# A change to a kernel

A Trainium2 kernel in Tile for eight cores. Each change is traced through the code before it is run; then its result is given, and at the end why.

## The inputs

From the reference program:

~~~python
kernel_name = 'mk_seq_preln_d1_jaxref_r8_f33dcc'
~~~

The reference program's inputs, by name, type and shape, before any split over the cores:

~~~text
L0_attn_X: bfloat16 [1, 2048, 256]
L0_attn_ln_g: bfloat16 [256]
L0_attn_ln_b: bfloat16 [256]
L0_attn_Wq: bfloat16 [256, 256]
L0_attn_bq: bfloat16 [256]
L0_attn_Wk: bfloat16 [256, 256]
L0_attn_bk: bfloat16 [256]
L0_attn_Wv: bfloat16 [256, 256]
L0_attn_bv: bfloat16 [256]
L0_attn_Wo: bfloat16 [256, 256]
L0_attn_bo: bfloat16 [256]
L0_ffn_SU_ug: bfloat16 [256]
L0_ffn_SU_dp: bfloat16 [1024]
L0_ffn_Wscale_ug: bfloat16 [2048]
L0_ffn_Wscale_dp: bfloat16 [256]
L0_ffn_W_up: bfloat16 [1024, 256]
L0_ffn_W_gate: bfloat16 [1024, 256]
L0_ffn_W_down: bfloat16 [256, 1024]
~~~

## The kernel

This version passes the check below.

~~~python
import itertools
import numpy as np
import ml_dtypes
import concourse.bass as bass
from concourse import mybir
dt = mybir.dt
AF = mybir.ActivationFunctionType
ALU = mybir.AluOpType
AX = mybir.AxisListType
BF, F32, I32 = dt.bfloat16, dt.float32, dt.int32
G = [list(range(8))]
NEG = -1.0e9
EPS = 1e-5
MARGIN = 280.0
KEYS = 64
LMAX = 1e30
def _had(n):
    h = np.array([[1.0]], np.float32)
    while h.shape[0] < n:
        h = np.block([[h, h], [h, -h]])
    return h
def _blk(a):
    return a.reshape(2, 128, 256).transpose(1, 0, 2).reshape(128, 512)
_CW = {}
NC0 = 128 * 3 + 36
def _consts():
    p = np.arange(128)
    tri = np.where(p[:, None] > p[None, :], NEG, 0.0)
    sel = np.zeros((128, 2, 17), np.float32)
    hm = np.zeros((128, 2), np.float32)
    for h in range(2):
        hm[32 * h:32 * h + 32, h] = 1.0
        for r in range(17):
            sel[32 * h + r, h, r] = 1.0
    parts = [
        ("ident", np.eye(128)),
        ("tri", tri),
        ("maskq", np.concatenate([tri.T[:, 0:64]] * 2, 1)),
        ("sel", sel.reshape(128, 34)),
        ("hm", hm),
        ("H", _blk(_had(256) / 16.0)),
        ("Hp", _had(128)),
        ("Hn", -_had(128)),
    ]
    off = 0
    for n, a in parts:
        _CW[n] = (off, off + a.shape[1])
        off += a.shape[1]
    return np.concatenate([a for _, a in parts], 1).astype(np.float32).astype(ml_dtypes.bfloat16)
def input_shard_spec():
    ax = ("core_a", "core_b", "hbm")
    return {
        "L0_attn_Wq": (None, ax),
        "L0_attn_Wk": (None, ax),
        "L0_attn_Wv": (None, ax),
        "L0_attn_bq": (ax,),
        "L0_attn_bk": (ax,),
        "L0_attn_bv": (ax,),
        "L0_ffn_W_up": (ax, None),
        "L0_ffn_W_gate": (ax, None),
        "L0_ffn_W_down": (ax, None),
        "L0_ffn_Wscale_dp": (ax,),
    }
def kernel(tc, ins, outs):
    nc = tc.nc
    V, A, T, P, SY = nc.vector, nc.scalar, nc.tensor, nc.gpsimd, nc.sync
    I = {k.split("_", 1)[1]: v for k, v in ins.items()}
    out = outs[0]
    cdram = nc.inline_tensor(_consts(), name="consts")
    ncw = cdram.shape[1]
    eng = mybir.EngineType
    with (
        tc.tile_pool(name="sb", bufs=1) as sb,
        tc.tile_pool(name="wk", bufs=2) as wk,
        tc.tile_pool(name="pp", bufs=4) as pp,
        tc.tile_pool(name="psS", bufs=2, space=bass.MemoryType.PSUM) as psS,
        tc.tile_pool(name="psA", bufs=1, space=bass.MemoryType.PSUM) as psA,
        tc.tile_pool(name="psM", bufs=3, space=bass.MemoryType.PSUM) as psM,
    ):
        def m(shape, d, name):
            return psM.tile(shape, d, name=name, tag="m")
        def cc(n, a=None, b=None):
            o, e = _CW[n]
            return cst[:, o + (a or 0): (e if b is None else o + b)]
        def gather(dst, src):
            with tc.collective(replica_groups=G, shared_outs=[dst], sems=1) as cl:
                (r,) = cl.sems
                inc = cl.remote_dma_broadcast_einops(dst, src, remote_sem=r, repeat="R p f -> S p R f")
                cl.wait_inc(r, inc, acquire=[dst])
        pid = SY.partition_id()
        xs = sb.tile([128, 2, 256], BF, name="xs")
        xr = I["attn_X"][0].rearrange("(c r j) d -> r c j d", c=4, r=8)
        for t in range(2):
            SY.dma_start(xs[:, t, :], xr[bass.ds(pid, 1), 2 * t:2 * t + 2].rearrange("r c j d -> (r c) j d"))
        cst = sb.tile([128, ncw], BF, name="cst")
        A.dma_start(cst[:, 0:NC0], cdram[:, 0:NC0])
        wraw = sb.tile([128, 3, 2, 32], BF, name="wraw")
        for i, n in enumerate("qkv"):
            A.dma_start(wraw[:, i], I[f"attn_W{n}"].rearrange("(k p) c -> p k c", p=128))
        gb = sb.tile([128, 2, 2], BF, name="gb")
        A.dma_start(gb[:, 0, :], I["attn_ln_g"].rearrange("(k p) -> p k", p=128))
        A.dma_start(gb[:, 1, :], I["attn_ln_b"].rearrange("(k p) -> p k", p=128))
        braw = sb.tile([1, 3, 32], BF, name="braw")
        for i, n in enumerate("qkv"):
            SY.dma_start(braw[:, i, :], I[f"attn_b{n}"].rearrange("(o c) -> o c", o=1))
        SY.dma_start(cst[:, NC0:ncw], cdram[:, NC0:ncw])
        wsu = sb.tile([128, 2, 1], BF, name="wsu")
        wn = sb.tile([128, 2, 256], BF, name="wn")
        wsd = sb.tile([32, 1], BF, name="wsd")
        wd = sb.tile([32, 1024], BF, name="wd")
        su = sb.tile([128, 2], BF, name="su")
        sd = sb.tile([128, 8], BF, name="sd")
        x4 = sb.tile([64, 4, 256], BF, name="x4")
        bob = sb.tile([64, 256], BF, name="bob")
        wo = sb.tile([128, 2, 256], BF, name="wo")
        SY.dma_start(wsu[:], I["ffn_Wscale_ug"].rearrange("(g r p) -> p g r", g=2, r=8)[:, :, bass.ds(pid, 1)])
        SY.dma_start(wn[:, 0, :], I["ffn_W_up"][:, :])
        SY.dma_start(wn[:, 1, :], I["ffn_W_gate"][:, :])
        SY.dma_start(su[:], I["ffn_SU_ug"].rearrange("(k p) -> p k", p=128))
        SY.dma_start(wd[:], I["ffn_W_down"][:, :])
        SY.dma_start(wsd[:], I["ffn_Wscale_dp"].rearrange("(p o) -> p o", o=1))
        SY.dma_start(sd[:], I["ffn_SU_dp"].rearrange("(k p) -> p k", p=128))
        SY.dma_start(bob[:], I["attn_bo"].rearrange("(o d) -> o d", o=1).to_broadcast([64, 256]))
        SY.dma_start(x4[:].unsqueeze(1), xr[bass.ds(pid, 1)].rearrange("r c j d -> j r c d"))
        SY.dma_start(wo[:], I["attn_Wo"].rearrange("(k p) d -> p k d", p=128))
        wqk = sb.tile([128, 2, 2, 128], BF, name="wqk")
        brow = sb.tile([1, 2, 128], BF, name="brow")
        onesr = sb.tile([1, 128], BF, name="onesr")
        onec = sb.tile([64, 1], BF, name="onec")
        gbf = sb.tile([128, 2, 2], F32, name="gbf")
        bcol = sb.tile([128, 4], F32, name="bcol")
        hmf = sb.tile([128, 2], F32, name="hmf")
        bvb = sb.tile([128, 32], F32, name="bvb")
        nb = sb.tile([128, 2, 256], BF, name="nb")
        xnT = sb.tile([128, 2, 2, 2, 64], BF, name="xnT")
        xa = [sb.tile([128, 8, 2, 64], BF, name=f"xa{c}") for c in range(2)]
        xa23 = sb.tile([128, 8, 2, 2, 64], BF, name="xa23")
        mhalf = sb.tile([128, 1], F32, name="mhalf")
        qT = [sb.tile([128, 512], BF, name=f"qT{c}") for c in range(4)]
        kT = [sb.tile([128, 512], BF, name=f"kT{c}") for c in range(4)]
        va = [sb.tile([128, 4, 2, 32], BF, name=f"va{c}") for c in range(4)]
        cm = [sb.tile([128, 4, 128], BF, name=f"cm{c}") for c in range(4)]
        kz = sb.tile([128, 2, KEYS], BF, name="kz")
        xb = sb.tile([64, 4, 256], F32, name="xb")
        flg = sb.tile([64, 4, 16], F32, name="flg")
        acc_sb = [sb.tile([64, 512], BF, name=f"acc{c}") for c in range(4)]
        ans = [sb.tile([64, 8, 32], BF, name=f"an{c}") for c in range(4)]
        rcv = [sb.tile([64, 8, 32], BF, name=f"rcv{c}") for c in range(4)]
        flall = sb.tile([64, 8, 2], BF, name="flall")
        wall = sb.tile([128, 8, 768], BF, name="wall")
        oall = [sb.tile([64, 8, 256], BF, name=f"oall{c}") for c in range(4)]
        def tok(c, k):
            return xa[c][:, :, k, :] if c < 2 else xa23[:, :, c - 2, k, :]
        def clear(c):
            P.memset(va[c][:], 0.0)
            P.memset(va[c][:, :, :, 16:17], 1.0)
            P.memset(cm[c][:], 0.0)
        mvs = [sb.tile([128, 2], F32, name=f"mv{t}") for t in range(2)]
        rss = [sb.tile([128, 1], F32, name=f"rs{t}") for t in range(2)]
        def stats(t):
            st = wk.tile([128, 6], F32, name="st")
            V.bn_stats(st[:], xs[:, t, :])
            V.bn_aggr(mvs[t][:], st[:])
            ve = wk.tile([128, 1], F32, name="ve")
            V.tensor_scalar(ve[:], mvs[t][:, 1:2], 1.0 + EPS, EPS * EPS, ALU.mult, ALU.add)
            P.tensor_tensor(rss[t][:], ve[:], mhalf[:], ALU.pow)
        def own(t):
            V.tensor_scalar(nb[:, t, :], xs[:, t, :], mvs[t][:, 0:1], rss[t][:], ALU.subtract, ALU.mult)
            pt = m([128, 2, 2, 64], BF, "pt")
            for k in range(2):
                T.transpose(pt[:, k].rearrange("p c n -> p (c n)"), nb[:, t, 128 * k:128 * k + 128], cc("ident"))
            for k in range(2):
                V.tensor_scalar(xnT[:, t, :, k, :], pt[:, k], gbf[:, 0, k:k + 1], gbf[:, 1, k:k + 1], ALU.mult, ALU.add)
            if t == 0:
                for c in range(2):
                    gather(xa[c][:].rearrange("p R k n -> p R (k n)"), xnT[:, 0, c].rearrange("p k n -> p (k n)"))
            else:
                gather(xa23[:].rearrange("p R c k n -> p R (c k n)"), xnT[:, 1].rearrange("p c k n -> p (c k n)"))
        def biases():
            pb_ = m([128, 34], F32, "pbias")
            for i in range(2):
                T.matmul(pb_[:, i:i + 1], lhsT=brow[:, i, :], rhs=onesr[:, 0:1], start=True, stop=True)
            T.matmul(pb_[:, 2:34], lhsT=onesr[:], rhs=braw[:, 2, :], start=True, stop=True)
            V.tensor_copy(bcol[:, 0:2], pb_[:, 0:2])
            V.tensor_copy(hmf[:], cc("hm"))
            V.tensor_scalar(bcol[:, 2:4], hmf[:], pb_[:, 1:2], None, ALU.mult)
            V.tensor_copy(bvb[:], pb_[:, 2:34])
        def proj_mm(c):
            pq = m([128, 512], F32, "pq")
            for k in range(2):
                T.matmul(pq[:], lhsT=wqk[:, 0, k, :], rhs=tok(c, k), start=k == 0, stop=k == 1)
            pk = m([128, 512], F32, "pk")
            for k in range(2):
                T.matmul(pk[:], lhsT=wqk[:, 1, k, :], rhs=tok(c, k), start=k == 0, stop=k == 1)
            return pq, pk
        def proj_evac(c, ps):
            pq, pk = ps
            V.tensor_scalar(qT[c][:], pq[:], bcol[:, 0:1], None, ALU.add)
            if c == 0:
                for h in range(2):
                    A.activation(kz[:, h], pk[:, 0:KEYS], AF.Identity, bias=bcol[:, 2 + h:3 + h], scale=hmf[:, h:h + 1])
                A.activation(kT[c][:], pk[:], AF.Identity, bias=bcol[:, 1:2])
            else:
                V.tensor_scalar(kT[c][:], pk[:], bcol[:, 1:2], None, ALU.add)
        def proj_max(c):
            mx = wk.tile([128, 4, 2], F32, name="mx")
            pm = m([128, 4, 2, KEYS], F32, "pm")
            for j in range(4):
                first = c == 0 and j == 0
                T.matmul(pm[:, j], lhsT=qT[c][:, 128 * j:128 * j + 128], rhs=kz[:], start=True, stop=not first)
                if first:
                    T.matmul(pm[:, j].rearrange("p h n -> p (h n)"), lhsT=cc("ident"), rhs=cc("maskq"), start=False, stop=True)
            V.tensor_reduce(mx[:], pm[:], axis=AX.X, op=ALU.max)
            V.tensor_scalar(cm[c][:, :, 0:64].rearrange("p j (h r) -> p j h r", h=2)[:, :, :, 16], mx[:], -1.0, -MARGIN,
                            ALU.mult, ALU.add)
        def proj_shift(c):
            ps = m([128, 4, 128], F32, "ps")
            for j in range(4):
                T.matmul(ps[:, j, :], lhsT=cm[c][:, j, :], rhs=cc("ident"), start=True, stop=True)
            V.tensor_tensor(qT[c][:], ps[:].rearrange("p j n -> p (j n)"), qT[c][:], ALU.add)
        def project(c):
            ps = proj_mm(c)
            proj_evac(c, ps)
            yield
            yield
            proj_max(c)
            yield
            proj_shift(c)
            yield
            yield from values(c)
        def values(c):
            pv = m([128, 4, 32], F32, "pv")
            for j in range(4):
                for e in range(2):
                    po = pv[64 * e:64 * e + 64, j, :]
                    for k in range(2):
                        T.matmul(po, lhsT=tok(c, k)[:, 2 * j + e, :],
                                 rhs=wraw[:, 2, k, :], start=k == 0, stop=k == 1)
            V.tensor_tensor(va[c][:, :, :, 0:16], pv[:].rearrange("p j (h r) -> p j h r", h=2),
                            bvb[:].rearrange("p (h r) -> p h r", h=2).unsqueeze(1).to_broadcast([128, 4, 2, 16]), ALU.add)
            yield
        accs, Ss, prs = {}, {}, {}
        def span(c, kb):
            return max(0, 128 * (kb - 4 * c))
        def scores(c, kb):
            kc, kj, q0, diag = kb // 4, kb % 4, span(c, kb), kb >= 4 * c
            S = Ss[c, kb] = psS.tile([128, 2, 512], F32, name="S", tag="S")
            if diag:
                for h in range(2):
                    T.matmul(S[:, h, q0:q0 + 128], lhsT=cc("ident"), rhs=cc("tri"), start=True, stop=True)
                for h in range(2):
                    p = slice(32 * h, 32 * h + 32)
                    T.matmul(S[:, h, q0:q0 + 128], lhsT=kT[kc][p, 128 * kj:128 * kj + 128], rhs=qT[c][p, q0:q0 + 128],
                             start=False, stop=True, skip_group_check=True)
                q0 += 128
            if q0 < 512:
                for h in range(2):
                    p = slice(32 * h, 32 * h + 32)
                    T.matmul(S[:, h, q0:512], lhsT=kT[kc][p, 128 * kj:128 * kj + 128], rhs=qT[c][p, q0:512],
                             start=True, stop=True, skip_group_check=True)
        def exps(c, kb):
            q0 = span(c, kb)
            pr = prs[c, kb] = pp.tile([128, 2, 512], BF, name="pr")
            A.activation(pr[:, :, q0:512], Ss.pop((c, kb))[:, :, q0:512], AF.Exp, scale=0.25)
        def av(c, kb):
            kc, kj, q0, nkb = kb // 4, kb % 4, span(c, kb), 4 * c + 4
            if kb == 0:
                accs[c] = psA.tile([128, 512], F32, name="acc", tag="acc")
            pr = prs.pop((c, kb))
            for h in range(2):
                T.matmul(accs[c][32 * h:32 * h + 32, q0:512], lhsT=va[kc][:, kj, h, :], rhs=pr[:, h, q0:512],
                         start=kb == 0, stop=kb == nkb - 1, tile_position=(0, 32 * h))
            if kb == nkb - 1:
                if c < 3:
                    V.tensor_copy(acc_sb[c][:], accs[c][0:64, :])
                else:
                    V.tensor_copy(acc_sb[c][:, 0:256], accs[c][0:64, 0:256])
                    A.copy(acc_sb[c][:, 256:512], accs[c][0:64, 256:512])
        def fin(c):
            pf = m([64, 8, 2, 17], F32, "pf")
            for s in range(8):
                T.matmul(pf[:, s].rearrange("p h r -> p (h r)"), lhsT=acc_sb[c][:, 64 * s:64 * s + 64], rhs=cc("sel")[0:64],
                         start=True, stop=True)
            rl = wk.tile([64, 8, 2], F32, name="rl")
            V.reciprocal(rl[:], pf[:, :, :, 16])
            V.tensor_tensor(ans[c][:].rearrange("p s (h r) -> p s h r", h=2), pf[:, :, :, 0:16],
                            rl[:].unsqueeze(3).to_broadcast([64, 8, 2, 16]), ALU.mult)
            V.tensor_scalar(flg[:, c].rearrange("p (s h) -> p s h", s=8), pf[:, :, :, 16], LMAX, None, ALU.is_le)
            with tc.collective(replica_groups=G, shared_outs=[rcv[c][:]], sems=1) as cl:
                (r,) = cl.sems
                inc = cl.remote_dma_broadcast_einops(rcv[c][:], ans[c][:], remote_sem=r, rearrange="R p S f -> S p R f")
                cl.wait_inc(r, inc, acquire=[rcv[c][:]])
            if c == 3:
                fl = wk.tile([64, 2], BF, name="fl")
                V.tensor_reduce(fl[:, 0:1], flg[:].rearrange("p c s -> p (c s)"), axis=AX.X, op=ALU.min)
                V.tensor_copy(fl[:, 1:2], fl[:, 0:1])
                gather(flall[:], fl[:])
            yield
        def prep():
            wsuf = sb.tile([128, 2, 1], F32, name="wsuf")
            suf = sb.tile([128, 2], F32, name="suf")
            wdf = sb.tile([32, 1], F32, name="wdf")
            wsc = sb.tile([128, 2, 256], BF, name="wsc")
            wds = sb.tile([32, 1024], BF, name="wds")
            P.tensor_copy(wsuf[:], wsu[:])
            P.tensor_copy(suf[:], su[:])
            P.tensor_scalar(wdf[:], wsd[:], 1.0 / 64, 1.0, ALU.mult, ALU.mult)
            for g in range(2):
                P.tensor_scalar(wsc[:, g, :], wn[:, g, :], wsuf[:, g, :], 1.0, ALU.mult, ALU.mult)
            P.tensor_scalar(wds[:], wd[:], wdf[:], 1.0, ALU.mult, ALU.mult)
            P.tensor_tensor(xb[:], x4[:], bob[:].unsqueeze(1).to_broadcast([64, 4, 256]), ALU.add)
            mine = sb.tile([128, 768], BF, name="mine")
            yield
            pw = m([128, 2, 2, 128], BF, "pw")
            for k in range(2):
                for g in range(2):
                    T.transpose(pw[:, k, g, :], wsc[:, g, 128 * k:128 * k + 128], cc("ident"))
            wT = sb.tile([128, 2, 256], BF, name="wT")
            V.tensor_copy(wT[:], pw[:].rearrange("p k g n -> p k (g n)"))
            yield
            pd = m([128, 8, 32], BF, "pd")
            for j in range(8):
                T.transpose(pd[:, j, :], wds[:, 128 * j:128 * j + 128], cc("ident")[0:32, 0:32])
            wdt = sb.tile([128, 8, 32], BF, name="wdt")
            V.tensor_copy(wdt[:], pd[:])
            yield
            ph1 = m([128, 2, 256], F32, "ph1")
            for k in range(2):
                for j in range(2):
                    T.matmul(ph1[:, k, :], lhsT=cc("H", 256 * j + 128 * k, 256 * j + 128 * k + 128), rhs=wT[:, j, :],
                             start=j == 0, stop=j == 1)
            for k in range(2):
                V.tensor_scalar(mine[:, 256 * k:256 * k + 256], ph1[:, k, :], suf[:, k:k + 1], None, ALU.mult)
            yield
            ph = m([128, 8, 32], F32, "ph")
            h8 = _had(8)
            for i in range(8):
                for j in range(8):
                    T.matmul(ph[:, i, :], lhsT=cc("Hp" if h8[i, j] > 0 else "Hn"), rhs=wdt[:, j, :],
                             start=j == 0, stop=j == 7)
                if i % 2:
                    yield
            V.tensor_tensor(mine[:, 512:768].rearrange("p (i o) -> p i o", i=8), ph[:],
                            sd[:].unsqueeze(2).to_broadcast([128, 8, 32]), ALU.mult)
            gather(wall[:], mine[:])
        def tail(c):
            pa = m([128, 2, 64], BF, "pa")
            for k in range(2):
                T.transpose(pa[:, k, :], rcv[c][:, 4 * k:4 * k + 4, :].rearrange("p r f -> p (r f)"), cc("ident")[0:64, 0:64])
            aT = wk.tile([128, 2, 64], BF, name="aT")
            V.tensor_copy(aT[:], pa[:])
            yield
            px = m([64, 256], F32, "px")
            for k in range(2):
                T.matmul(px[:], lhsT=aT[:, k, :], rhs=wo[:, k, :], start=k == 0, stop=k == 1)
            x2 = wk.tile([64, 256], F32, name="x2")
            V.tensor_tensor(x2[:], px[:], xb[:, c, :], ALU.add)
            st = wk.tile([64, 6], F32, name="st2")
            V.bn_stats(st[:], x2[:])
            mv = wk.tile([64, 2], F32, name="mv2")
            V.bn_aggr(mv[:], st[:])
            ve = wk.tile([64, 1], F32, name="ve2")
            V.tensor_scalar(ve[:], mv[:, 1:2], EPS, None, ALU.add)
            rs = wk.tile([64, 1], F32, name="rs2")
            P.tensor_tensor(rs[:], ve[:], mhalf[0:64, :], ALU.pow)
            yield
            yield
            n = wk.tile([64, 256], BF, name="n")
            V.tensor_scalar(n[:], x2[:], mv[:, 0:1], rs[:], ALU.subtract, ALU.mult)
            yield
            pn = m([128, 2, 64], BF, "pn")
            for k in range(2):
                T.transpose(pn[:, k, :], n[:, 128 * k:128 * k + 128], cc("ident")[0:64, 0:64])
            u = wk.tile([128, 2, 64], BF, name="u")
            V.tensor_copy(u[:], pn[:])
            yield
            pg = m([128, 8, 64], F32, "pg")
            for i in range(8):
                for k in range(2):
                    T.matmul(pg[:, i, :], lhsT=wall[:, i, 256 * k + 128:256 * k + 256], rhs=u[:, k, :], start=k == 0, stop=k == 1)
            yield
            th = wk.tile([128, 8, 64], F32, name="th")
            A.activation(th[:], pg[:], AF.Tanh, scale=0.5)
            pup = m([128, 8, 64], F32, "pup")
            for i in range(8):
                for k in range(2):
                    T.matmul(pup[:, i, :], lhsT=wall[:, i, 256 * k:256 * k + 128], rhs=u[:, k, :], start=k == 0, stop=k == 1)
            z1 = wk.tile([128, 8, 64], F32, name="z1")
            V.scalar_tensor_tensor(z1[:], th[:], 1.0, pg[:], ALU.add, ALU.mult)
            yield
            z = wk.tile([128, 8, 64], BF, name="z")
            V.tensor_tensor(z[:], z1[:], pup[:], ALU.mult)
            yield
            po = m([64, 256], F32, "po")
            for i in range(8):
                T.matmul(po[:], lhsT=z[:, i, :], rhs=wall[:, :, 512 + 32 * i:544 + 32 * i], start=i == 0, stop=i == 7)
            os_ = wk.tile([64, 256], BF, name="os")
            V.tensor_tensor(os_[:], po[:], x2[:], ALU.add)
            gather(oall[c][:], os_[:])
            SY.dma_start(out[0, 512 * c:512 * c + 512].rearrange("(r j) d -> j r d", r=8), oall[c][:])
            yield
        def run(*gs):
            for _ in itertools.chain(*gs):
                pass
        warm = sb.tile([128, 512], BF, name="warm")
        def heat(n):
            if n:
                w = psA.tile([128, 512], F32, name="heat", tag="acc")
                for _ in range(n):
                    T.matmul(w[:], lhsT=warm[:, 0:128], rhs=warm[:], start=True, stop=True)
        with tc.manual_schedule(engines={eng.PE, eng.Activation, eng.DVE, eng.Pool}):
            V.memset(warm[:], 0.0)
            P.memset(mhalf[:], -0.5)
            P.memset(brow[:], 0.0)
            P.memset(brow[:, 1, 0:64].rearrange("o (g r) -> o g r", r=32)[:, :, 16:17], 1.0)
            P.memset(onesr[:], 1.0)
            P.memset(onec[:], 1.0)
            P.memset(wqk[:], 0.0)
            clear(0)
            heat(10)
            stats(0)
            for i in range(2):
                A.copy(wqk[:, i, :, 0:64].rearrange("p k (h r) -> p k h r", h=2)[:, :, :, 0:16],
                       wraw[:, i].rearrange("p k (h r) -> p k h r", h=2))
            V.tensor_copy(gbf[:], gb[:])
            own(0)
            stats(1)
            for i in range(2):
                P.tensor_copy(brow[:, i, 0:64].rearrange("o (h r) -> o h r", h=2)[:, :, 0:16],
                              braw[:, i, :].rearrange("o (h r) -> o h r", h=2))
            biases()
            own(1)
            clear(1)
            heat(3)
            a0 = proj_mm(0)
            proj_evac(0, a0)
            run(values(0))
            heat(3)
            proj_max(0)
            a1 = proj_mm(1)
            heat(2)
            proj_shift(0)
            proj_evac(1, a1)
            clear(2)
            clear(3)
            heat(2)
            steps = [(c, kb) for c in range(4) for kb in range(4 * c + 4)]
            fill = {n: [] for n in range(len(steps))}
            def put(g, *at):
                for n in at:
                    fill[n].append(g)
            def each(f, *a):
                f(*a)
                yield
            put(each(proj_max, 1), 0)
            put(each(proj_shift, 1), 1)
            put(values(1), 2)
            put(prep(), 2, 3, 4, 5, 6, 7, 8, 9, 10, 11)
            put(fin(0), 6)
            put(project(2), 5, 6, 7, 9, 10)
            put(tail(0), *range(11, 23))
            put(fin(1), 15)
            put(project(3), 16, 17, 18, 20, 21)
            put(tail(1), *range(21, 34))
            put(fin(2), 27)
            put(tail(2), *range(31, 40))
            scores(*steps[0])
            for n, (c, kb) in enumerate(steps):
                for g in fill[n]:
                    next(g, None)
                if n + 1 < len(steps):
                    scores(*steps[n + 1])
                exps(c, kb)
                if n:
                    av(*steps[n - 1])
            av(*steps[-1])
            run(*[g for n in fill for g in fill[n]], fin(3), tail(3))
~~~

## The check

Each version is built for the chip and then run in the instruction-level simulator with its race detector on. The run must end, and the outputs must be finite and agree with the reference within bounds. A version can fail by a data race, a semaphore race, a deadlock, NaN or inf, wrong values, a read of memory that it has not written, or a refusal by the build. The simulator fills memory that was never written with NaN and refuses most reads of bytes that still belong to an earlier tile. Tile gives a tile its slot at its first write; tiles of one tag take their slots in the order in which the code first writes them, while other ready work may be reordered; a deadlock over slots is found when the kernel is built.

## Change 1, to the kernel above

~~~diff
--- before.py
+++ after.py
@@ -22,25 +22,23 @@
 def _blk(a):
     return a.reshape(2, 128, 256).transpose(1, 0, 2).reshape(128, 512)
 _CW = {}
-NC0 = 128 * 3 + 36
+NC0 = 128 * 3 + 2
 def _consts():
     p = np.arange(128)
     tri = np.where(p[:, None] > p[None, :], NEG, 0.0)
-    sel = np.zeros((128, 2, 17), np.float32)
     hm = np.zeros((128, 2), np.float32)
     for h in range(2):
         hm[32 * h:32 * h + 32, h] = 1.0
-        for r in range(17):
-            sel[32 * h + r, h, r] = 1.0
+    half = np.concatenate([np.eye(128)[:, 64 * (r % 2):64 * (r % 2) + 64] for r in range(8)], 1)
     parts = [
         ("ident", np.eye(128)),
         ("tri", tri),
         ("maskq", np.concatenate([tri.T[:, 0:64]] * 2, 1)),
-        ("sel", sel.reshape(128, 34)),
         ("hm", hm),
         ("H", _blk(_had(256) / 16.0)),
         ("Hp", _had(128)),
         ("Hn", -_had(128)),
+        ("half", half),
     ]
     off = 0
     for n, a in parts:
@@ -67,7 +65,7 @@
     I = {k.split("_", 1)[1]: v for k, v in ins.items()}
     out = outs[0]
     cdram = nc.inline_tensor(_consts(), name="consts")
-    ncw = cdram.shape[1]
+    ncw = cdram.shape[1] - 512
     eng = mybir.EngineType
     with (
         tc.tile_pool(name="sb", bufs=1) as sb,
@@ -94,16 +92,27 @@
             SY.dma_start(xs[:, t, :], xr[bass.ds(pid, 1), 2 * t:2 * t + 2].rearrange("r c j d -> (r c) j d"))
         cst = sb.tile([128, ncw], BF, name="cst")
         A.dma_start(cst[:, 0:NC0], cdram[:, 0:NC0])
-        wraw = sb.tile([128, 3, 2, 32], BF, name="wraw")
-        for i, n in enumerate("qkv"):
-            A.dma_start(wraw[:, i], I[f"attn_W{n}"].rearrange("(k p) c -> p k c", p=128))
+        wqk = sb.tile([128, 2, 2, 128], BF, name="wqk")
+        brow = sb.tile([1, 2, 128], BF, name="brow")
+        V.memset(wqk[:], 0.0)
+        V.memset(brow[:], 0.0)
+        V.memset(brow[:, 1, 0:64].rearrange("o (g r) -> o g r", r=32)[:, :, 16:17], 1.0)
+        for i, n in enumerate("qk"):
+            for h in range(2):
+                A.dma_start(wqk[:, i, :, 32 * h:32 * h + 16],
+                            I[f"attn_W{n}"][:, 16 * h:16 * h + 16].rearrange("(k p) c -> p k c", p=128))
         gb = sb.tile([128, 2, 2], BF, name="gb")
         A.dma_start(gb[:, 0, :], I["attn_ln_g"].rearrange("(k p) -> p k", p=128))
         A.dma_start(gb[:, 1, :], I["attn_ln_b"].rearrange("(k p) -> p k", p=128))
-        braw = sb.tile([1, 3, 32], BF, name="braw")
-        for i, n in enumerate("qkv"):
-            SY.dma_start(braw[:, i, :], I[f"attn_b{n}"].rearrange("(o c) -> o c", o=1))
+        for i, n in enumerate("qk"):
+            SY.dma_start(brow[:, i, 0:64].rearrange("o (h r) -> o h r", h=2)[:, :, 0:16],
+                         I[f"attn_b{n}"].rearrange("(o h r) -> o h r", o=1, h=2))
+        wv = sb.tile([128, 2, 32], BF, name="wv")
+        SY.dma_start(wv[:], I["attn_Wv"].rearrange("(k p) c -> p k c", p=128))
+        bv = sb.tile([1, 32], BF, name="bv")
+        SY.dma_start(bv[:], I["attn_bv"].rearrange("(o c) -> o c", o=1))
         SY.dma_start(cst[:, NC0:ncw], cdram[:, NC0:ncw])
+        hs = sb.tile([128, 64], BF, name="hs")
         wsu = sb.tile([128, 2, 1], BF, name="wsu")
         wn = sb.tile([128, 2, 256], BF, name="wn")
         wsd = sb.tile([32, 1], BF, name="wsd")
@@ -122,11 +131,10 @@
         SY.dma_start(sd[:], I["ffn_SU_dp"].rearrange("(k p) -> p k", p=128))
         SY.dma_start(bob[:], I["attn_bo"].rearrange("(o d) -> o d", o=1).to_broadcast([64, 256]))
         SY.dma_start(x4[:].unsqueeze(1), xr[bass.ds(pid, 1)].rearrange("r c j d -> j r c d"))
+        SY.dma_start(hs[:].unsqueeze(1), cdram[:, ncw:ncw + 512].rearrange("p (r n) -> p r n", r=8)[:, bass.ds(pid, 1), :])
         SY.dma_start(wo[:], I["attn_Wo"].rearrange("(k p) d -> p k d", p=128))
-        wqk = sb.tile([128, 2, 2, 128], BF, name="wqk")
-        brow = sb.tile([1, 2, 128], BF, name="brow")
         onesr = sb.tile([1, 128], BF, name="onesr")
-        onec = sb.tile([64, 1], BF, name="onec")
+        onec = sb.tile([128, 1], BF, name="onec")
         gbf = sb.tile([128, 2, 2], F32, name="gbf")
         bcol = sb.tile([128, 4], F32, name="bcol")
         hmf = sb.tile([128, 2], F32, name="hmf")
@@ -137,16 +145,15 @@
         xa23 = sb.tile([128, 8, 2, 2, 64], BF, name="xa23")
         mhalf = sb.tile([128, 1], F32, name="mhalf")
         qT = [sb.tile([128, 512], BF, name=f"qT{c}") for c in range(4)]
-        kT = [sb.tile([128, 512], BF, name=f"kT{c}") for c in range(4)]
+        kT = [sb.tile([128, 2, 512], BF, name=f"kT{c}") for c in range(4)]
         va = [sb.tile([128, 4, 2, 32], BF, name=f"va{c}") for c in range(4)]
         cm = [sb.tile([128, 4, 128], BF, name=f"cm{c}") for c in range(4)]
         kz = sb.tile([128, 2, KEYS], BF, name="kz")
         xb = sb.tile([64, 4, 256], F32, name="xb")
-        flg = sb.tile([64, 4, 16], F32, name="flg")
-        acc_sb = [sb.tile([64, 512], BF, name=f"acc{c}") for c in range(4)]
-        ans = [sb.tile([64, 8, 32], BF, name=f"an{c}") for c in range(4)]
-        rcv = [sb.tile([64, 8, 32], BF, name=f"rcv{c}") for c in range(4)]
-        flall = sb.tile([64, 8, 2], BF, name="flall")
+        flg = sb.tile([128, 4, 8], F32, name="flg")
+        ans = [sb.tile([128, 8, 32], BF, name=f"an{c}") for c in range(4)]
+        rcv = [sb.tile([128, 8, 32], BF, name=f"rcv{c}") for c in range(4)]
+        flall = sb.tile([128, 8, 2], BF, name="flall")
         wall = sb.tile([128, 8, 768], BF, name="wall")
         oall = [sb.tile([64, 8, 256], BF, name=f"oall{c}") for c in range(4)]
         def tok(c, k):
@@ -172,16 +179,21 @@
             for k in range(2):
                 V.tensor_scalar(xnT[:, t, :, k, :], pt[:, k], gbf[:, 0, k:k + 1], gbf[:, 1, k:k + 1], ALU.mult, ALU.add)
             if t == 0:
-                for c in range(2):
-                    gather(xa[c][:].rearrange("p R k n -> p R (k n)"), xnT[:, 0, c].rearrange("p k n -> p (k n)"))
+                with tc.collective(replica_groups=G, shared_outs=[xa[0][:], xa[1][:]], sems=2) as cl:
+                    for c in range(2):
+                        inc = cl.remote_dma_broadcast_einops(
+                            xa[c][:].rearrange("p R k n -> p R (k n)"), xnT[:, 0, c].rearrange("p k n -> p (k n)"),
+                            remote_sem=cl.sems[c], repeat="R p f -> S p R f")
+                    for c in range(2):
+                        cl.wait_inc(cl.sems[c], inc, acquire=[xa[c][:]])
             else:
                 gather(xa23[:].rearrange("p R c k n -> p R (c k n)"), xnT[:, 1].rearrange("p c k n -> p (c k n)"))
         def biases():
             pb_ = m([128, 34], F32, "pbias")
             for i in range(2):
                 T.matmul(pb_[:, i:i + 1], lhsT=brow[:, i, :], rhs=onesr[:, 0:1], start=True, stop=True)
-            T.matmul(pb_[:, 2:34], lhsT=onesr[:], rhs=braw[:, 2, :], start=True, stop=True)
-            V.tensor_copy(bcol[:, 0:2], pb_[:, 0:2])
+            T.matmul(pb_[:, 2:34], lhsT=onesr[:], rhs=bv[:], start=True, stop=True)
+            V.tensor_copy(bcol[:, 0:1], pb_[:, 0:1])
             V.tensor_copy(hmf[:], cc("hm"))
             V.tensor_scalar(bcol[:, 2:4], hmf[:], pb_[:, 1:2], None, ALU.mult)
             V.tensor_copy(bvb[:], pb_[:, 2:34])
@@ -199,9 +211,11 @@
             if c == 0:
                 for h in range(2):
                     A.activation(kz[:, h], pk[:, 0:KEYS], AF.Identity, bias=bcol[:, 2 + h:3 + h], scale=hmf[:, h:h + 1])
-                A.activation(kT[c][:], pk[:], AF.Identity, bias=bcol[:, 1:2])
-            else:
-                V.tensor_scalar(kT[c][:], pk[:], bcol[:, 1:2], None, ALU.add)
+            for h in range(2):
+                if c == 0:
+                    A.activation(kT[c][:, h], pk[:], AF.Identity, bias=bcol[:, 2 + h:3 + h], scale=hmf[:, h:h + 1])
+                else:
+                    V.tensor_scalar(kT[c][:, h], pk[:], hmf[:, h:h + 1], bcol[:, 2 + h:3 + h], ALU.mult, ALU.add)
         def proj_max(c):
             mx = wk.tile([128, 4, 2], F32, name="mx")
             pm = m([128, 4, 2, KEYS], F32, "pm")
@@ -235,7 +249,7 @@
                     po = pv[64 * e:64 * e + 64, j, :]
                     for k in range(2):
                         T.matmul(po, lhsT=tok(c, k)[:, 2 * j + e, :],
-                                 rhs=wraw[:, 2, k, :], start=k == 0, stop=k == 1)
+                                 rhs=wv[:, k, :], start=k == 0, stop=k == 1)
             V.tensor_tensor(va[c][:, :, :, 0:16], pv[:].rearrange("p j (h r) -> p j h r", h=2),
                             bvb[:].rearrange("p (h r) -> p h r", h=2).unsqueeze(1).to_broadcast([128, 4, 2, 16]), ALU.add)
             yield
@@ -245,57 +259,42 @@
         def scores(c, kb):
             kc, kj, q0, diag = kb // 4, kb % 4, span(c, kb), kb >= 4 * c
             S = Ss[c, kb] = psS.tile([128, 2, 512], F32, name="S", tag="S")
-            if diag:
-                for h in range(2):
-                    T.matmul(S[:, h, q0:q0 + 128], lhsT=cc("ident"), rhs=cc("tri"), start=True, stop=True)
-                for h in range(2):
-                    p = slice(32 * h, 32 * h + 32)
-                    T.matmul(S[:, h, q0:q0 + 128], lhsT=kT[kc][p, 128 * kj:128 * kj + 128], rhs=qT[c][p, q0:q0 + 128],
-                             start=False, stop=True, skip_group_check=True)
-                q0 += 128
-            if q0 < 512:
-                for h in range(2):
-                    p = slice(32 * h, 32 * h + 32)
-                    T.matmul(S[:, h, q0:512], lhsT=kT[kc][p, 128 * kj:128 * kj + 128], rhs=qT[c][p, q0:512],
-                             start=True, stop=True, skip_group_check=True)
+            for h in range(2):
+                T.matmul(S[:, h, q0:512], lhsT=kT[kc][:, h, 128 * kj:128 * kj + 128], rhs=qT[c][:, q0:512],
+                         start=True, stop=not diag)
+                if diag:
+                    T.matmul(S[:, h, q0:q0 + 128], lhsT=cc("ident"), rhs=cc("tri"), start=False, stop=True)
         def exps(c, kb):
             q0 = span(c, kb)
             pr = prs[c, kb] = pp.tile([128, 2, 512], BF, name="pr")
             A.activation(pr[:, :, q0:512], Ss.pop((c, kb))[:, :, q0:512], AF.Exp, scale=0.25)
         def av(c, kb):
-            kc, kj, q0, nkb = kb // 4, kb % 4, span(c, kb), 4 * c + 4
+            kc, kj = kb // 4, kb % 4
             if kb == 0:
-                accs[c] = psA.tile([128, 512], F32, name="acc", tag="acc")
+                accs[c] = psA.tile([128, 4, 2, 17], F32, name="acc", tag="acc")
             pr = prs.pop((c, kb))
-            for h in range(2):
-                T.matmul(accs[c][32 * h:32 * h + 32, q0:512], lhsT=va[kc][:, kj, h, :], rhs=pr[:, h, q0:512],
-                         start=kb == 0, stop=kb == nkb - 1, tile_position=(0, 32 * h))
-            if kb == nkb - 1:
-                if c < 3:
-                    V.tensor_copy(acc_sb[c][:], accs[c][0:64, :])
-                else:
-                    V.tensor_copy(acc_sb[c][:, 0:256], accs[c][0:64, 0:256])
-                    A.copy(acc_sb[c][:, 256:512], accs[c][0:64, 256:512])
-        def fin(c):
-            pf = m([64, 8, 2, 17], F32, "pf")
-            for s in range(8):
-                T.matmul(pf[:, s].rearrange("p h r -> p (h r)"), lhsT=acc_sb[c][:, 64 * s:64 * s + 64], rhs=cc("sel")[0:64],
-                         start=True, stop=True)
-            rl = wk.tile([64, 8, 2], F32, name="rl")
-            V.reciprocal(rl[:], pf[:, :, :, 16])
-            V.tensor_tensor(ans[c][:].rearrange("p s (h r) -> p s h r", h=2), pf[:, :, :, 0:16],
-                            rl[:].unsqueeze(3).to_broadcast([64, 8, 2, 16]), ALU.mult)
-            V.tensor_scalar(flg[:, c].rearrange("p (s h) -> p s h", s=8), pf[:, :, :, 16], LMAX, None, ALU.is_le)
+            for j in range(max(0, kb - 4 * c), 4):
+                for h in range(2):
+                    T.matmul(accs[c][:, j, h, :], lhsT=pr[:, h, 128 * j:128 * j + 128], rhs=va[kc][:, kj, h, 0:17],
+                             start=kb == 0, stop=kb == 4 * c + j, skip_group_check=True)
+            if kb == 4 * c + 3:
+                rl = wk.tile([128, 4, 2], F32, name="rl")
+                V.reciprocal(rl[:], accs[c][:, :, :, 16])
+                for e in range(2):
+                    V.tensor_tensor(ans[c][:].rearrange("p (j e) (h r) -> p j e h r", e=2, h=2)[:, :, e], accs[c][:, :, :, 0:16],
+                                    rl[:].unsqueeze(3).to_broadcast([128, 4, 2, 16]), ALU.mult)
+                V.tensor_scalar(flg[:, c].rearrange("p (s h) -> p s h", h=2), accs[c][:, :, :, 16], LMAX, None, ALU.is_le)
+                send(c)
+        def send(c):
             with tc.collective(replica_groups=G, shared_outs=[rcv[c][:]], sems=1) as cl:
                 (r,) = cl.sems
                 inc = cl.remote_dma_broadcast_einops(rcv[c][:], ans[c][:], remote_sem=r, rearrange="R p S f -> S p R f")
                 cl.wait_inc(r, inc, acquire=[rcv[c][:]])
             if c == 3:
-                fl = wk.tile([64, 2], BF, name="fl")
+                fl = wk.tile([128, 2], BF, name="fl")
                 V.tensor_reduce(fl[:, 0:1], flg[:].rearrange("p c s -> p (c s)"), axis=AX.X, op=ALU.min)
                 V.tensor_copy(fl[:, 1:2], fl[:, 0:1])
                 gather(flall[:], fl[:])
-            yield
         def prep():
             wsuf = sb.tile([128, 2, 1], F32, name="wsuf")
             suf = sb.tile([128, 2], F32, name="suf")
@@ -344,9 +343,10 @@
                             sd[:].unsqueeze(2).to_broadcast([128, 8, 32]), ALU.mult)
             gather(wall[:], mine[:])
         def tail(c):
-            pa = m([128, 2, 64], BF, "pa")
-            for k in range(2):
-                T.transpose(pa[:, k, :], rcv[c][:, 4 * k:4 * k + 4, :].rearrange("p r f -> p (r f)"), cc("ident")[0:64, 0:64])
+            pa = m([128, 2, 64], F32, "pa")
+            for k in range(2):
+                T.matmul(pa[:, k, :], lhsT=rcv[c][:, 4 * k:4 * k + 4, :].rearrange("p r f -> p (r f)"), rhs=hs[:],
+                         start=True, stop=True)
             aT = wk.tile([128, 2, 64], BF, name="aT")
             V.tensor_copy(aT[:], pa[:])
             yield
@@ -411,24 +411,15 @@
         with tc.manual_schedule(engines={eng.PE, eng.Activation, eng.DVE, eng.Pool}):
             V.memset(warm[:], 0.0)
             P.memset(mhalf[:], -0.5)
-            P.memset(brow[:], 0.0)
-            P.memset(brow[:, 1, 0:64].rearrange("o (g r) -> o g r", r=32)[:, :, 16:17], 1.0)
             P.memset(onesr[:], 1.0)
             P.memset(onec[:], 1.0)
-            P.memset(wqk[:], 0.0)
             clear(0)
-            heat(10)
+            heat(11)
             stats(0)
-            for i in range(2):
-                A.copy(wqk[:, i, :, 0:64].rearrange("p k (h r) -> p k h r", h=2)[:, :, :, 0:16],
-                       wraw[:, i].rearrange("p k (h r) -> p k h r", h=2))
+            stats(1)
             V.tensor_copy(gbf[:], gb[:])
+            biases()
             own(0)
-            stats(1)
-            for i in range(2):
-                P.tensor_copy(brow[:, i, 0:64].rearrange("o (h r) -> o h r", h=2)[:, :, 0:16],
-                              braw[:, i, :].rearrange("o (h r) -> o h r", h=2))
-            biases()
             own(1)
             clear(1)
             heat(3)
@@ -456,13 +447,10 @@
             put(each(proj_shift, 1), 1)
             put(values(1), 2)
             put(prep(), 2, 3, 4, 5, 6, 7, 8, 9, 10, 11)
-            put(fin(0), 6)
             put(project(2), 5, 6, 7, 9, 10)
             put(tail(0), *range(11, 23))
-            put(fin(1), 15)
             put(project(3), 16, 17, 18, 20, 21)
             put(tail(1), *range(21, 34))
-            put(fin(2), 27)
             put(tail(2), *range(31, 40))
             scores(*steps[0])
             for n, (c, kb) in enumerate(steps):
@@ -474,4 +462,4 @@
                 if n:
                     av(*steps[n - 1])
             av(*steps[-1])
-            run(*[g for n in fill for g in fill[n]], fin(3), tail(3))
+            run(*[g for n in fill for g in fill[n]], tail(3))
~~~

### Trace

1. The diff, hunk by hunk.
 - Constants: `sel` (34 columns) goes, `half` (512 columns) is appended; `NC0` becomes 386; `ncw` drops the last 512 columns.
 - Loads: `wraw`/`braw` go. `wqk` and `brow` are memset on Vector, then filled by DMA; `wv`, `bv` and `hs` are new.
 - Shapes: `kT` [128,2,512]; `flg`, `ans`, `rcv`, `flall` on 128 partitions; `acc_sb` gone.
 - `own(0)`: one collective with two semaphores.
 - `biases`: `bv` replaces the old row; only `bcol[:, 0:1]` and 2:4 are written.
 - `proj_evac`: `kT` per head, masked by `hmf`. `values` reads `wv`.
 - `scores`: full 128-partition contraction, mask added afterwards.
 - `av`: `acc` is [128,4,2,17], token rows on partitions, eight groups per tile; `fin` becomes the end of `av` plus `send`.
 - `tail`: matmul with `hs` instead of transposes.
 - Schedule: `heat(11)`, `biases` ahead of `own(0)`, `fin` steps removed.

2. Constants. ident 128, tri 128, maskq 128, hm 2 give 386, which equals `NC0`. `half` is last and 8*64 = 512 wide, so `ncw` ends exactly before it, and `cdram[:, ncw:ncw + 512]` reads it. `cc("half")` is never called, so `cst` is not overrun.

3. Are `wqk` and `brow` fully written before use? `V.memset(wqk[:], 0.0)` precedes the DMAs into `wqk[:, i, :, 32 * h:32 * h + 16]`; destination and source are both [128,2,16]. In `brow`, head columns 0:16 and 32:48 come by DMA; columns 16 and 48 of row 1 hold 1.0. The bytes overlap the memset, and Tile tracks that write-after-write. Every byte has a writer under the same name.

4. `biases` before `own(0)`. It reads `brow`, `onesr`, `bv` and `cc("hm")`, all issued earlier. `bcol[:, 1:2]` has no writer now; its former readers, the two `kT` evacuations, now take `bcol[:, 2 + h:3 + h]`. No unwritten read remains there.

5. `kT` masking. For head h, rows 32h..32h+31 are pk plus bias, and row 32h+16 is 1. All other rows are 0*pk + 0 = 0. `qT` rows 64..127 are zero because those `wqk` columns and biases are zero. The full contraction therefore yields the head's own score plus the shift row.

6. `scores`, diagonal case, c = 0, kb = 1: q0 = 128. The first matmul starts the group on columns 128:512 of bank h; the ident/tri matmul follows at once with `start=False` on 128:256, whose bits the first one just set, so it adds. Heads occupy different banks (512 fp32 = 2 KiB each). The other head cannot clear these bits.

7. The gather with two semaphores. Each send has its own `cl.sems[c]`, and each wait names the same one with `acquire=[xa[c][:]]`. Both transfers have the same shape, so using the last `inc` for both is consistent. A mixed increment is not visible.

8. `av`, c = 0, kb = 0. The tile is 4*2*17 = 136 fp32 = 544 bytes, in a single PSUM bank on all four quadrants. The loop issues, in order, (j,h) = (0,0), (0,1), (1,0), ..., (3,1), each with `start=kb==0`, that is True. Does a start touch only its own 17 columns? The Trainium skill's page on PSUM says no: the `first_mm` flag clears the written bits of the whole 2 KiB bank on the quadrants written, leaving data in place. So (0,1) clears the bits (0,0) set, (1,0) clears those of (0,1), and so on. After kb = 0 the only set bits belong to (3,1), columns 119..135.

9. c = 0, kb = 1: j runs 1..3 with `start=False`. For (1,0), columns 34..50 have clear bits, so the matmul overwrites the block-0 sum rather than adding, and sets the bits. The same happens for (1,1), (2,0), (2,1), (3,0). Only (3,1) adds. At kb = 2 and 3 the bits are set and sums accumulate normally.
 Group (0,h) of c = 0 has one contribution, kb = 0, so it survives.

10. Middle and last trips. For c = 2, kb = 0 again starts eight groups, and kb = 1 overwrites seven of them; kb = 2..11 then add. For c = 3, kb runs 0..15 and the loss is the same. Could something issued between restore the bits? Between `av(c,0)` and `av(c,1)` no line writes this bank: `scores` and fill work use psS and psM tiles, and `heat` has already ended. MATMULs also finish in program order, so the clearing is certain. `skip_group_check=True` quiets a check on such groups; it does not change the start flags.

11. Consequence. For every row outside the first 128 tokens, head 0 omits keys 0..127 from both numerator and column 16; head 1 does too unless j = 3. `V.reciprocal(rl[:], accs[c][:, :, :, 16])` then normalises over the remaining keys. Is that zero anywhere? Each row still has its diagonal block with its own key, and block 0 was only one part of the sum, so a denominator stays positive unless scores spread very far below the early keys' maximum. The result is finite but an average over the wrong key set: for tokens 128..255, half or more of the causal keys vanish.

12. Remaining places. `ans` is written for e = 0 and 1 from block j, so destination core S = 2j + e receives block j's 128 rows. `hs` picks half S % 2, and the matmul gives [128,64] in fp32: consistent with `x4`. `va[...][0:17]` is written by `clear` and `values`. Banks: psS 4, psA 1, psM 3, total 8. `send(c)` for c < 3 runs at kb = 4c+3, several steps before `tail(c)`. PSUM is read by Vector with one PSUM tensor and one SBUF tensor, which is allowed.

13. Weighing. No printed line shows a build refusal, race, deadlock or unwritten read. The bank-wide clear in `av` is certain on every schedule and drops key block 0 from nearly all of the output rows. The forecast is finite output that disagrees with the reference; a remote alternative is a zero denominator giving inf.

Verdict before the run: it gives wrong values (chance of passing: 5 in 100).

### Result

The version produced NaN or inf.

~~~text
concourse.bass_interp.WorkerFailure: Worker process crashed during simulation: 1 (exit code 1), 2 (exit code 1), 3 (exit code 1), 4 (exit code 1), 5 (exit code 1), 6 (exit code 1), 7 (exit code 1), 8 (exit code 1)
Worker 1 raised bass_rust.NonfiniteError: rl_470 has 592 nonfinite elements, 3.61328125%
(The other workers' errors are in this exception's `raised`, and on stderr.)
~~~

## Trying a fix

Steps 8 to 10 found the fault. The lost key block leaves some column-16 denominators zero, likely by `exp` underflow, so `V.reciprocal` writes inf into `rl_470`. The 3.61328125% equals 37 of `rl`'s 1,024 elements; 592 is sixteen times 37, a factor the message leaves unexplained.

~~~diff
--- before.py
+++ after.py
@@ -273,9 +273,11 @@
             if kb == 0:
                 accs[c] = psA.tile([128, 4, 2, 17], F32, name="acc", tag="acc")
+                T.matmul(accs[c][:].rearrange("p j h r -> p (j h r)"), lhsT=warm[:, 0:128], rhs=warm[:, 0:136],
+                         start=True, stop=True)
             pr = prs.pop((c, kb))
             for j in range(max(0, kb - 4 * c), 4):
                 for h in range(2):
                     T.matmul(accs[c][:, j, h, :], lhsT=pr[:, h, 128 * j:128 * j + 128], rhs=va[kc][:, kj, h, 0:17],
-                             start=kb == 0, stop=kb == 4 * c + j, skip_group_check=True)
+                             start=False, stop=kb == 4 * c + j, skip_group_check=True)
             if kb == 4 * c + 3:
                 rl = wk.tile([128, 4, 2], F32, name="rl")
~~~

The zero `warm` operands write all 136 columns once with `start=True`; no later matmul of that `acc` tile clears a bit, so all eight groups add every key block. The denominator again holds the early keys that set the shift. The bank count stays 8 and the new write waits for the old readers like the former first one. The remaining risk is a second fault in the routing, `hs` or the collectives, not reached before; the trace found none. Chance of passing: 82 in 100.

The patched version passed the check.

The pass confirms that the single zero start restores the sums: `rl` is finite and the outputs agree; the patched version was not run on a chip. It cures the fault and keeps the token-row layout, at four extra matmuls. The printed lines show no second place. The cause's "denominators zero" is too narrow, since one merely too small to invert also gives inf. The factor of sixteen comes from `to_broadcast([128, 4, 2, 16])`, which reads each `rl` element 16 times.

## Why change 1 failed

The deciding rule is the one step 8 takes from the Trainium skill's page on PSUM: a start clears written bits over the bank on the quadrants its output touches. Before the change the two heads wrote `accs[c][32 * h:32 * h + 32, q0:512]`, in different quadrants, so neither start reached the other's bits. A chip would be harmed too: the page measures this loss on trn2 silicon, without an error.

The trace in hindsight. Steps 8 to 10 found the cause; the forecast went wrong on how it shows. Step 11 held that "a denominator stays positive unless scores spread very far below the early keys' maximum" and step 13 called a zero denominator "remote". The size of the surviving terms was never computed.

The printed lines give it: `mx[:], -1.0, -MARGIN` with `MARGIN = 280.0`, and `AF.Exp, scale=0.25`, so the best of the first 64 keys yields only about e^-70, while fp32 normals end near e^-87. That leaves about 17 in the exponent, some 70 raw score units. The lost keys 0..127 include all 64 of those keys, so nothing bounds the remaining sum from below. The score spread depends on inputs that are not printed, but the thin margin was visible, and inf arises in `rl` before any output can be compared.

To carry over. When several accumulation groups are open at once on the same quadrants of a PSUM bank, issue at most one start there, ahead of all their other matmuls (with none, zero the region first); and when lost terms feed a reciprocal, work out the exponent left by the softmax shift before forecasting finite values.
